# A change to a kernel

A Trainium2 kernel in Tile for eight cores. Each change is traced through the code before it is run; then its result is given, and at the end why.

## The inputs

From the reference program:

~~~python
kernel_name = 'mk_seq_preln_d2_jaxref_r8_0decce'
~~~

The reference program's inputs, by name, type and shape, before any split over the cores:

~~~text
L0_attn_x: bfloat16 [8, 512, 128]
L0_attn_w_qkv: bfloat16 [384, 128]
L0_attn_w_proj: bfloat16 [128, 128]
L0_attn_b_proj: bfloat16 [128]
L0_ffn_Wr: bfloat16 [128, 8]
L0_ffn_br: bfloat16 [8]
L0_ffn_W1: bfloat16 [8, 128, 128]
L0_ffn_b1: bfloat16 [8, 128]
L0_ffn_W2: bfloat16 [8, 128, 128]
L0_ffn_b2: bfloat16 [8, 128]
L1_attn_Wq: bfloat16 [128, 128]
L1_attn_bq: bfloat16 [128]
L1_attn_Wk: bfloat16 [128, 128]
L1_attn_bk: bfloat16 [128]
L1_attn_Wv: bfloat16 [128, 128]
L1_attn_bv: bfloat16 [128]
L1_attn_Wo: bfloat16 [128, 128]
L1_attn_bo: bfloat16 [128]
L1_ffn_w_gate: bfloat16 [352, 128]
L1_ffn_w_up: bfloat16 [352, 128]
L1_ffn_w_down: bfloat16 [128, 352]
~~~

## The kernel

This version passes the check below.

~~~python
import concourse.bass as bass
import concourse.tile as tile
from concourse import mybir
from concourse.masks import make_identity
from concourse.kernels.custom_comms.mesh import tile_mesh_allgather_device
F32 = mybir.dt.float32
BF = mybir.dt.bfloat16
F16 = mybir.dt.float16
I32 = mybir.dt.int32
ALU = mybir.AluOpType
ACTF = mybir.ActivationFunctionType
AX = mybir.AxisListType
P = 128
NT = 4
H = 16
HD = 8
E = 8
CAP = 512.0
EPS = 1e-5
FFI = 352
ICH = [(0, 128), (128, 128), (256, 96)]
BIG = 1.0e30
XBIAS = 10.5
CMARGIN = 1.02
MAGIC = 1.5 * 2.0**22
ALL = [list(range(8))]
def input_shard_spec():
    return {"L0_attn_x": (("core_a", "core_b", "hbm"), None, None)}
class K:
    pass
def bcast_rows(ap, n):
    return ap.unsqueeze(0).to_broadcast([n, ap.shape[0]]) if hasattr(ap, "to_broadcast") else ap
def kernel(tc, ins, outs):
    nc = tc.nc
    out = outs[0]
    V, S, G, T = nc.vector, nc.scalar, nc.gpsimd, nc.tensor
    from contextlib import ExitStack
    es = ExitStack()
    with es:
        cst = es.enter_context(tc.sbuf_pool(name="cst", bufs=1))
        wk = es.enter_context(tc.sbuf_pool(name="wk", bufs=2))
        pp = es.enter_context(tc.sbuf_pool(name="pp", bufs=4))
        psS = es.enter_context(tc.psum_pool(name="psS", bufs=2))
        psO = es.enter_context(tc.psum_pool(name="psO", bufs=1))
        psM = es.enter_context(tc.psum_pool(name="psM", bufs=3))
        tail = [False]
        def mtile(shape, dt=F32):
            if tail[0]:
                return psS.tile(shape, dt, name="s", tag="s")
            return psM.tile(shape, dt, name="misc", tag="misc")
        x_bf = cst.tile([P, NT, P], BF, name="x_bf")
        nc.sync.dma_start(out=x_bf[:], in_=ins["L0_attn_x"][0].rearrange("(p t) c -> p t c", t=NT))
        wqkv = cst.tile([P, 3, P], BF, name="wqkv")
        nc.scalar.dma_start(out=wqkv[:], in_=ins["L0_attn_w_qkv"][:, :].rearrange("(k p) c -> p k c", p=P))
        def load_w(name, eng):
            t = cst.tile([P, P], BF, name="w_" + name)
            eng.dma_start(out=t[:], in_=ins[name][:, :])
            return t
        def bc_load(name, n, eng):
            t = cst.tile([P, n], BF, name="b_" + name)
            src = ins[name][:].unsqueeze(0).broadcast_to([P, n])
            eng.dma_start(out=t[:], in_=src)
            return t
        def col_load(name, eng):
            t = cst.tile([P, 1], BF, name="c_" + name)
            eng.dma_start(out=t[:], in_=ins[name][:].unsqueeze(1))
            return t
        wproj = load_w("L0_attn_w_proj", nc.sync)
        bproj = bc_load("L0_attn_b_proj", P, nc.sync)
        wr_bf = cst.tile([P, E], BF, name="wr_bf")
        nc.sync.dma_start(out=wr_bf[:], in_=ins["L0_ffn_Wr"][:, :])
        br_bc = bc_load("L0_ffn_br", E, nc.sync)
        w1 = cst.tile([P, E, P], BF, name="w1")
        nc.sync.dma_start(out=w1[:], in_=ins["L0_ffn_W1"][:, :, :].rearrange("e d f -> d e f"))
        w2 = cst.tile([P, E, P], BF, name="w2")
        nc.sync.dma_start(out=w2[:], in_=ins["L0_ffn_W2"][:, :, :].rearrange("e f d -> f e d"))
        b2pad = cst.tile([P, P], BF, name="b2pad")
        b1m = cst.tile([P, E, P], BF, name="b1m")
        b1t = cst.tile([2 * E, P], BF, name="b1t")
        nc.sync.dma_start(out=b1t[0:E, :], in_=ins["L0_ffn_b1"][:, :])
        nc.sync.dma_start(out=b1t[E : 2 * E, :], in_=ins["L0_ffn_b1"][:, :])
        wa = [load_w("L1_attn_" + n, nc.sync) for n in ("Wq", "Wk", "Wv", "Wo")]
        bv = bc_load("L1_attn_bv", P, nc.sync)
        bcol, bcols = [], []
        for i, n in enumerate(("L1_attn_bk", "L1_attn_bq")):
            tb = col_load(n, nc.sync)
            tf = cst.tile([P, 1], F32, name="bcol%d" % i)
            bcols.append((tf, tb))
            bcol.append(tf)
        bo = bc_load("L1_attn_bo", P, nc.sync)
        wgu = cst.tile([P, 2, 3, P], BF, name="wgu")
        zero_wgu = wgu[:].rearrange("p i k c -> p (i k c)").bitcast(F32)
        V.memset(zero_wgu, 0.0)
        for i, n in enumerate(("L1_ffn_w_gate", "L1_ffn_w_up")):
            nc.sync.dma_start(out=wgu[:, i, 0:2, :], in_=ins[n][0:256, :].rearrange("(k p) c -> p k c", p=P))
            nc.sync.dma_start(out=wgu[0:96, i, 2, :], in_=ins[n][256:352, :])
        wdn = cst.tile([P, FFI], BF, name="wdn")
        nc.sync.dma_start(out=wdn[:], in_=ins["L1_ffn_w_down"][:, :])
        def zero(eng, ap):
            ap = ap.bitcast(F32)
            if eng is S:
                S.activation(ap, zero1[:].broadcast_to([P, ap.shape[1]]), ACTF.Copy)
            else:
                eng.memset(ap, 0.0)
        S.preload_act_table_set("natural_log_exp_and_others")
        vaug = cst.tile([P, NT, H, 2 * HD + 1], BF, name="vaug")
        kz = cst.tile([P, H, NT * P], BF, name="kz")
        kzf = kz[:].rearrange("p h n -> p (h n)")
        ones_bf = cst.tile([P, P], BF, name="ones_bf")
        V.memset(ones_bf[:], 1.0)
        idb = cst.tile([P, P], BF, name="idb")
        V.memset(idb[:], 0.0)
        make_identity(nc, idb[:], nomemset=True)
        zero1 = cst.tile([P, 1], F32, name="zero1")
        V.memset(zero1[:], 0.0)
        onesf = cst.tile([P, P], F32, name="onesf")
        V.memset(onesf[:], 1.0)
        idf = cst.tile([P, P], F32, name="idf")
        G.tensor_copy(idf[:], idb[:])
        for g, eng in ((0, V), (1, S), (2, S)):
            zero(eng, kzf[:, g * 2048 : (g + 1) * 2048])
        hm = cst.tile([P, P], BF, name="hm")
        V.memset(hm[:], 0.0)
        hmf = cst.tile([P, H], F32, name="hmf")
        G.affine_select(hmf[:], onesf[:, 0:H], pattern=[[-HD, H]], compare_op=ALU.is_ge, fill=0.0, base=0, channel_multiplier=1)
        G.affine_select(hm[:, 0:H], hmf[:], pattern=[[HD, H]], compare_op=ALU.is_ge, fill=0.0, base=HD - 1, channel_multiplier=-1)
        rep = []
        for i, slots in enumerate(((0, 3, 2), (1, 2, 1), (0, 2, 1), (2, 3, 1))):
            r_ = cst.tile([P, 4, P], BF, name="rep%d" % i)
            zero(G, r_[:].rearrange("p g k -> p (g k)"))
            rv = r_[:].rearrange("p g (j r d) -> p (g j) r d", j=4, d=HD)
            nrep = len(range(*slots))
            V.tensor_copy(rv[:, :, slots[0] : slots[1] : slots[2], :], idb[:].rearrange("p (h d) -> p h d", d=HD).unsqueeze(2).broadcast_to([P, H, nrep, HD]))
            rep.append(r_)
        tmp4 = cst.tile([P, 4], F32, name="tmp4")
        one24 = cst.tile([P, 1], F32, name="one24")
        G.affine_select(tmp4[:], onesf[:, 0:4], pattern=[[-32, 4]], compare_op=ALU.is_equal, fill=0.0, base=-24, channel_multiplier=1)
        V.tensor_reduce(one24[:, 0:1], tmp4[:], axis=AX.X, op=ALU.add)
        cb = cst.tile([P, NT * P], BF, name="cb")
        zero(G, cb[:])
        sel = cst.tile([P, 2, 4, 4, 32], BF, name="sel")
        svs = []
        for i, sc_ in enumerate((HD**0.5, 128.0**0.5)):
            sv = cst.tile([P, 16], F32, name="sv%d" % i)
            V.memset(sv[:], -sc_)
            svs.append(sv)
        def build_sel(i):
            zero(G, sel[:, i].rearrange("p g j r -> p (g j r)"))
            G.affine_select(sel[:, i, :, :, 24], svs[i][:].rearrange("p (g j) -> p g j", g=4), pattern=[[-4, 4], [-1, 4]], compare_op=ALU.is_equal, fill=0.0, base=0, channel_multiplier=1)
        build_sel(0)
        zero(G, kzf[:, 3 * 2048 : 4 * 2048])
        V.memset(vaug[:, :, :, 2 * HD], 1.0)
        epsm = cst.tile([P, NT], F32, name="epsm")
        V.memset(epsm[:], -0.5)
        ohg = cst.tile([P, NT, P], BF, name="ohg")
        def transpose_w(src_ap, dst_ap, rows, eng):
            ps = mtile([P, P], BF)
            T.transpose(ps[: src_ap.shape[1], :rows], src_ap, idb[:rows, :rows])
            if eng is S:
                S.copy(dst_ap, ps[: src_ap.shape[1], :rows])
            else:
                eng.tensor_copy(dst_ap, ps[: src_ap.shape[1], :rows])
        wT = cst.tile([P, 8, P], BF, name="wT")
        for i in range(3):
            transpose_w(wqkv[:, i, :], wT[:, i, :], P, V if i != 1 else S)
        def late_constants():
            V.memset(ohg[:], 0.0)
            G.tensor_copy(wr[:], wr_bf[:])
            G.iota(revi[:], pattern=[[0, NT], [-1, E]], base=E, channel_multiplier=0, allow_small_or_imprecise_dtypes=True)
            zero(G, b2pad[:])
            nc.sync.dma_start(out=b2pad[0:E, :], in_=ins["L0_ffn_b2"][:, :])
            nc.sync.dma_start(out=b2pad[E : 2 * E, :], in_=ins["L0_ffn_b2"][:, :])
            G.tensor_copy(wpf[:, 0, :], wT[:, 3, :])
            zero(G, b1m[:].rearrange("p e f -> p (e f)"))
            G.tensor_copy(b1b[:], b1t[:].unsqueeze(1).broadcast_to([2 * E, E, P]))
            G.affine_select(b1m[0 : 2 * E, :, :], b1b[:], pattern=[[-1, E], [0, P]], compare_op=ALU.is_equal, fill=0.0, base=-E, channel_multiplier=1)
            G.affine_select(b1m[0:E, :, :], b1b[0:E], pattern=[[-1, E], [0, P]], compare_op=ALU.is_equal, fill=-BIG, base=0, channel_multiplier=1)
            G.tensor_copy(idh[:], idb[:])
            G.affine_select(tri_s[:], ones_bf[:], pattern=[[1, P]], compare_op=ALU.is_gt, fill=0.0, base=0, channel_multiplier=-1)
            G.affine_select(tri_i[:], ones_bf[:], pattern=[[1, P]], compare_op=ALU.is_ge, fill=0.0, base=0, channel_multiplier=-1)
            G.affine_select(rm[:], onesf[0:1, 0:1].unsqueeze(2).unsqueeze(3).broadcast_to([1, 8, 8, E]), pattern=[[1, 8], [-1, 8], [0, E]], compare_op=ALU.is_gt, fill=0.0, base=0, channel_multiplier=0)
            V.tensor_copy(rmm[:], rm[:, bass.ds(pid, 1), :, :].rearrange("p a b c -> p (a b) c"))
            build_sel(1)
            for tf, tb in bcols:
                G.tensor_copy(tf[:], tb[:])
        wr = cst.tile([P, E], F32, name="wr")
        revi = cst.tile([P, NT, E], F32, name="revi")
        b1b = cst.tile([2 * E, E, P], BF, name="b1b")
        idh = cst.tile([P, P], F16, name="idh")
        tri_s = cst.tile([P, P], BF, name="tri_s")
        tri_i = cst.tile([P, P], BF, name="tri_i")
        rm = cst.tile([1, 8, 8, E], F32, name="rm")
        rmm = cst.tile([1, 8, E], F32, name="rmm")
        wpf = cst.tile([P, 2, P], F32, name="wpf")
        pid = nc.vector.partition_id()
        def layernorm(xin, dst, ts, act=False):
            n = len(ts)
            st = wk.tile([P, NT, 6], F32, name="st")
            mv = wk.tile([P, NT, 2], F32, name="mv")
            ve = wk.tile([P, NT], F32, name="ve")
            rs = wk.tile([P, NT], F32, name="rs")
            for i, t in enumerate(ts):
                V.bn_stats(st[:, i, :], xin[:, t, :])
                V.bn_aggr(mv[:, i, :], st[:, i, :])
            if act:
                S.activation(ve[:, 0:n], mv[:, 0:n, 1], ACTF.Ln, bias=EPS)
                S.activation(rs[:, 0:n], ve[:, 0:n], ACTF.Exp, scale=-0.5)
            else:
                V.tensor_scalar(ve[:, 0:n], mv[:, 0:n, 1], EPS, None, op0=ALU.add)
                G.tensor_tensor(rs[:, 0:n], ve[:, 0:n], epsm[:, 0:n], op=ALU.pow)
            for i, t in enumerate(ts):
                V.tensor_scalar(dst[:, t, :], xin[:, t, :], mv[:, i, 0:1], rs[:, i : i + 1], op0=ALU.subtract, op1=ALU.mult)
        def xT_split(xn, xTh, xTl, ts):
            ps = mtile([P, NT, P])
            n = len(ts)
            for i, t in enumerate(ts):
                T.transpose(ps[:, i, :], xn[:, t, :], idf[:])
            src = ps[:, 0:n, :].rearrange("p a b -> p (a b)")
            sl = slice(ts[0] * P, (ts[-1] + 1) * P)
            S.copy(xTh[:, sl], src)
            V.tensor_tensor(xTl[:, sl], src, xTh[:, sl], op=ALU.subtract)
        def split(src, hi, lo, eng=None):
            if eng is S:
                S.copy(hi, src)
            else:
                V.tensor_copy(hi, src)
            V.tensor_tensor(lo, src, hi, op=ALU.subtract)
        q3 = cst.tile([P, 4, NT * P], BF, name="q3")
        fillers, late_fillers = [], []
        def attention(layer, xT, wrow, wkey, wv, bval, bc, scale, post):
            xTh, xTl = xT
            hi = [cst.tile([P, NT * P], BF, name="hi%d%d" % (layer, i)) for i in range(2)]
            lo = [cst.tile([P, NT * P], BF, name="lo%d%d" % (layer, i)) for i in range(2)]
            sq = [cst.tile([P, NT * P], BF, name="sq%d%d" % (layer, i)) for i in range(2)]
            pc = [mtile([P, NT * P]) for i in range(2)]
            pn = [psS.tile([P, 2, NT * P], F32, name="s", tag="s") for i in range(2)]
            for i, w in enumerate((wkey, wrow)):
                T.matmul(pc[i][:], lhsT=w, rhs=xTh[:], start=True, stop=False)
            for i, w in enumerate((wkey, wrow)):
                T.matmul(pc[i][:], lhsT=w, rhs=xTl[:], start=False, stop=True)
            for i in range(2):
                bias = {} if bc is None else {"bias": bc[1 - i][:, 0:1]}
                S.activation(sq[i][:], pc[i][:], ACTF.Square, **bias)
                T.matmul(pn[i][:, 0, :], lhsT=hm[:], rhs=sq[i][:], start=True, stop=True)
            def hilo(i):
                if bc is None:
                    if i == 1:
                        S.copy(hi[i][:], pc[i][:])
                    else:
                        V.tensor_copy(hi[i][:], pc[i][:])
                    V.tensor_tensor(lo[i][:], pc[i][:], hi[i][:], op=ALU.subtract)
                else:
                    b_ = bc[1 - i][:, 0:1]
                    if i == 1:
                        S.activation(hi[i][:], pc[i][:], ACTF.Identity, bias=b_)
                    else:
                        V.tensor_scalar(hi[i][:], pc[i][:], b_, None, op0=ALU.add)
                    V.scalar_tensor_tensor(lo[i][:], pc[i][:], b_, hi[i][:], op0=ALU.add, op1=ALU.subtract)
            hilo(0)
            k2 = wk.tile([H, 1], F32, name="k2")
            V.tensor_reduce(k2[:], pn[0][0:H, 0, :], axis=AX.X, op=ALU.max)
            V.tensor_scalar(k2[:], k2[:], (scale * CMARGIN) ** 2, 1e-12, op0=ALU.mult, op1=ALU.add)
            cl = wk.tile([H, NT * P], F32, name="cl")
            S.activation(cl[:], pn[1][0:H, 0, :], ACTF.Ln, scale=k2[:, 0:1], bias=1e-12)
            S.activation(cb[0:H, :], cl[:], ACTF.Exp, scale=0.5)
            hilo(1)
            def prep(g):
                ps = mtile([P, NT * P])
                T.matmul(ps[:], lhsT=rep[2][:, g, :], rhs=hi[0][:], start=True, stop=False)
                T.matmul(ps[:], lhsT=rep[3][:, g, :], rhs=lo[0][:], start=False, stop=True)
                k3 = wk.tile([P, NT * P], BF, name="k3")
                V.tensor_scalar(k3[:], ps[:], one24[:, 0:1], None, op0=ALU.add)
                for j in range(4):
                    dst, src = kz[32 * j : 32 * j + 32, 4 * g + j, :], k3[32 * j : 32 * j + 32, :]
                    if g >= 2:
                        nc.sync.dma_start(out=dst, in_=src)
                    elif g == 0 or j < 2:
                        V.tensor_copy(dst, src)
                    else:
                        G.tensor_copy(dst, src)
                ps = mtile([P, NT * P])
                T.matmul(ps[:], lhsT=rep[0][:, g, :], rhs=hi[1][:], start=True, stop=False)
                T.matmul(ps[:], lhsT=rep[1][:, g, :], rhs=lo[1][:], start=False, stop=False)
                T.matmul(ps[:], lhsT=sel[:, layer, g, :, :].rearrange("p j r -> p (j r)"), rhs=cb[:], start=False, stop=True)
                if g == 0:
                    S.copy(q3[:, g, :], ps[:])
                else:
                    V.tensor_copy(q3[:, g, :], ps[:])
            prep(0)
            psv = mtile([P, NT, P])
            for t in range(NT):
                T.matmul(psv[:, t, :], lhsT=xTh[:, t * P : (t + 1) * P], rhs=wv, start=True, stop=False)
                T.matmul(psv[:, t, :], lhsT=xTl[:, t * P : (t + 1) * P], rhs=wv, start=False, stop=True)
            vsrc = psv[:].rearrange("p t (h d) -> p (t h) d", h=H)
            va = vaug[:].rearrange("p t h d -> p (t h) d")
            if bval is not None:
                vf = wk.tile([P, NT, P], F32, name="vf")
                V.tensor_tensor(vf[:], psv[:], bval[:].unsqueeze(1).broadcast_to([P, NT, P]), op=ALU.add)
                vsrc = vf[:].rearrange("p t (h d) -> p (t h) d", h=H)
            split(vsrc, va[:, :, 0:HD], va[:, :, HD : 2 * HD])
            items = [(nb, hp) for nb in range(NT) for hp in range(H // 2)]
            O = {}
            def emit_s(nb, hp):
                s = psS.tile([P, 2, NT, P], F32, name="s")
                p = pp.tile([P, 2, NT, P], F16, name="p")
                with tc.high_priority():
                    for j in range(2):
                        h = hp * 2 + j
                        for mt in range(NT):
                            T.matmul(s[:, j, mt, :], lhsT=kz[:, h, mt * P : (mt + 1) * P], rhs=q3[:, h // 4, nb * P : (nb + 1) * P], start=True, stop=True)
                S.activation(p[:], s[:], ACTF.Exp, scale=scale, bias=XBIAS)
                return p
            def emit_pv(nb, hp, p):
                if hp == 0:
                    O[nb] = psO.tile([P, H, 2 * HD + 1], F32, name="o")
                for j in range(2):
                    h = hp * 2 + j
                    for mt in range(NT):
                        T.matmul(O[nb][:, h, :], lhsT=p[:, j, mt, :], rhs=vaug[:, mt, h, :], start=(mt == 0), stop=(mt == NT - 1))
            prev = None
            for k, it in enumerate(items):
                p = emit_s(*it)
                if k < 3:
                    prep(k + 1)
                if prev is not None:
                    emit_pv(*prev)
                    if prev[1] == H // 2 - 1:
                        post(prev[0], O[prev[0]])
                if k >= 3 and fillers:
                    fillers.pop(0)()
                if k >= 17 and late_fillers:
                    late_fillers.pop(0)()
                prev = (*it, p)
            emit_pv(*prev)
            tail[0] = True
            post(prev[0], O[prev[0]])
            tail[0] = False
        def att_proj(o, wp32):
            rec = wk.tile([P, H], F32, name="rec")
            u = wk.tile([P, H, HD], F32, name="u")
            with tc.high_priority():
                V.reciprocal(rec[:], o[:, :, 2 * HD])
                V.tensor_reduce(u[:], o[:, :, 0 : 2 * HD].rearrange("p h (r d) -> p h d r", r=2), axis=AX.X, op=ALU.add)
            a = wk.tile([P, H, HD], F32, name="a")
            V.tensor_tensor(a[:], u[:], rec[:].unsqueeze(2).broadcast_to([P, H, HD]), op=ALU.mult)
            ps = mtile([P, P])
            T.transpose(ps[:], a[:].rearrange("p h d -> p (h d)"), idf[:])
            aT = wk.tile([P, P], F32, name="aT")
            V.tensor_copy(aT[:], ps[:])
            pj = mtile([P, P])
            T.matmul(pj[:], lhsT=aT[:], rhs=wp32, start=True, stop=True)
            return pj
        xn0 = cst.tile([P, NT, P], F32, name="xn0")
        layernorm(x_bf, xn0, range(NT), act=True)
        xT0 = [cst.tile([P, NT * P], BF, name="xT0%d" % i) for i in range(2)]
        xT_split(xn0, xT0[0], xT0[1], list(range(NT)))
        xres0 = cst.tile([P, NT, P], F32, name="xres0")
        G.tensor_tensor(xres0[:], x_bf[:], bproj[:].unsqueeze(1).broadcast_to([P, NT, P]), op=ALU.add)
        x1 = cst.tile([P, NT, P], F32, name="x1")
        xn1 = cst.tile([P, NT, P], F32, name="xn1")
        oh = cst.tile([P, NT, E], BF, name="oh")
        ysb = cst.tile([P, NT, P], F32, name="ysb")
        def post0(nb, o):
            pj = att_proj(o, wpf[:, 0, :])
            V.tensor_tensor(x1[:, nb, :], pj[:], xres0[:, nb, :], op=ALU.add)
            layernorm(x1, xn1, [nb])
            pt = mtile([P, P])
            T.transpose(pt[:], xn1[:, nb, :], idf[:])
            xTf = wk.tile([P, P], F32, name="xTf")
            xTb = wk.tile([P, 2, P], BF, name="xTb")
            V.tensor_copy(xTf[:], pt[:])
            (S.copy if nb == NT - 1 else G.tensor_copy)(xTb[:, 0, :], xTf[:])
            G.tensor_tensor(xTb[:, 1, :], xTf[:], xTb[:, 0, :], op=ALU.subtract)
            pl = mtile([P, E])
            T.matmul(pl[:], lhsT=xTf[:], rhs=wr[:], start=True, stop=True)
            lg = wk.tile([P, E], F32, name="lg")
            V.tensor_tensor(lg[:], pl[:], br_bc[:], op=ALU.add)
            mx = wk.tile([P, 1], F32, name="mx")
            V.tensor_reduce(mx[:], lg[:], axis=AX.X, op=ALU.max)
            nmx = wk.tile([P, 1], F32, name="nmx")
            V.tensor_scalar(nmx[:], mx[:], -1.0, None, op0=ALU.mult)
            el = wk.tile([P, E], F32, name="el")
            ssum = wk.tile([P, 1], F32, name="ssum")
            S.activation(el[:], lg[:], ACTF.Exp, bias=nmx[:, 0:1], accum_out=ssum[:])
            key = wk.tile([P, E], F32, name="key")
            V.scalar_tensor_tensor(key[:], lg[:], mx[:, 0:1], revi[:, 0, :], op0=ALU.is_equal, op1=ALU.mult)
            km = wk.tile([P, 1], F32, name="km")
            V.tensor_reduce(km[:], key[:], axis=AX.X, op=ALU.max)
            V.tensor_scalar(oh[:, nb, :], key[:], km[:, 0:1], None, op0=ALU.is_equal)
            if nb == NT - 1:
                exchange()
            V.tensor_scalar(ohg[:, nb, 0:E], oh[:, nb, :], ssum[:, 0:1], None, op0=ALU.mult)
            V.scalar_tensor_tensor(ohg[:, nb, E : 2 * E], oh[:, nb, :], ssum[:, 0:1], ohg[:, nb, 0:E], op0=ALU.mult, op1=ALU.subtract)
            g2 = wk.tile([P, 1], F32, name="g2")
            g1 = wk.tile([P, 1], F32, name="g1")
            V.reciprocal(g1[:], ssum[:])
            V.tensor_tensor(g2[:], g1[:], g1[:], op=ALU.mult)
            pg = mtile([P, P], BF)
            T.transpose(pg[:], ohg[:, nb, :], idb[:])
            ogT = wk.tile([P, P], BF, name="ogT")
            V.tensor_copy(ogT[:], pg[:])
            hsb = wk.tile([P, 2, E, P], BF, name="hsb")
            for half in range(2):
                ph = mtile([P, 4, P])
                for j in range(4):
                    e = half * 4 + j
                    T.matmul(ph[:, j, :], lhsT=w1[:, e, :], rhs=xTb[:, 0, :], start=True, stop=False)
                    T.matmul(ph[:, j, :], lhsT=w1[:, e, :], rhs=xTb[:, 1, :], start=False, stop=False)
                    T.matmul(ph[:, j, :], lhsT=b1m[:, e, :], rhs=ogT[:], start=False, stop=True)
                hs = slice(half * 4, half * 4 + 4)
                if nb == NT - 1:
                    S.activation(hsb[:, 0, hs, :], ph[:], ACTF.Relu)
                else:
                    V.tensor_scalar(hsb[:, 0, hs, :], ph[:], 0.0, None, op0=ALU.max)
                V.scalar_tensor_tensor(hsb[:, 1, hs, :], ph[:], 0.0, hsb[:, 0, hs, :], op0=ALU.max, op1=ALU.subtract)
            py = mtile([P, P])
            T.matmul(py[:], lhsT=ogT[:], rhs=b2pad[:], start=True, stop=False)
            for i in range(2):
                for e in range(E):
                    T.matmul(py[:], lhsT=hsb[:, i, e, :], rhs=w2[:, e, :], start=False, stop=(i == 1 and e == E - 1))
            V.tensor_scalar(ysb[:, nb, :], py[:], g2[:, 0:1], None, op0=ALU.mult)
        transpose_w(wproj[:], wT[:, 3, :], P, V)
        late_constants()
        for i in range(4):
            fillers.append(lambda i=i: transpose_w(wa[i][:], wT[:, 4 + i, :], P, V))
        fillers.append(lambda: G.tensor_copy(wpf[:, 1, :], wT[:, 7, :]))
        def fp4(src3, dst3, nblk, rows, pool, tag, X=V):
            am = pool.tile([P, nblk], F32, name=tag + "am")
            sc = pool.tile([P, nblk], F32, name=tag + "sc")
            iv = pool.tile([P, nblk], F32, name=tag + "iv")
            a = pool.tile([P, nblk, 16], F32, name=tag + "a")
            e = pool.tile([P, nblk, 16], F32, name=tag + "e")
            r = slice(0, rows)
            V.tensor_reduce(am[r], src3, axis=AX.X, op=ALU.max, apply_absolute_value=True)
            V.tensor_scalar(sc[r], am[r], 1.0 / 6.0, 1e-12, op0=ALU.mult, op1=ALU.max)
            V.reciprocal(iv[r], sc[r])
            V.tensor_scalar(iv[r], iv[r], 1.0 - 2.0**-20, None, op0=ALU.mult)
            X.tensor_tensor(a[r], src3, iv[r].unsqueeze(2).broadcast_to([rows, nblk, 16]), op=ALU.mult)
            af = a[:].rearrange("p b k -> p (b k)")
            ef = e[:].rearrange("p b k -> p (b k)")
            V.tensor_scalar(ef[r].bitcast(I32), af[r].bitcast(I32), 0x7F800000, None, op0=ALU.bitwise_and)
            V.tensor_scalar(ef[r], ef[r], 1.0, MAGIC, op0=ALU.max, op1=ALU.mult)
            X.tensor_tensor(af[r], ef[r], af[r], op=ALU.add)
            X.tensor_tensor(af[r], af[r], ef[r], op=ALU.subtract)
            X.tensor_tensor(dst3, a[r], sc[r].unsqueeze(2).broadcast_to([rows, nblk, 16]), op=ALU.mult)
        wguq = cst.tile([P, 6, P], F32, name="wguq")
        wdnq = cst.tile([P, FFI], F32, name="wdnq")
        wguT = cst.tile([P, 2, 2, FFI], BF, name="wguT")
        wdT = cst.tile([P, 2, 3, P], BF, name="wdT")
        hls = {}
        def hilo_w(key, src_ap, rows):
            n = src_ap.shape[1]
            hl = cst.tile([P, 2, P], BF, name="hl%d" % key)
            G.tensor_copy(hl[:rows, 0, :n], src_ap)
            G.tensor_tensor(hl[:rows, 1, :n], src_ap, hl[:rows, 0, :n], op=ALU.subtract)
            hls[key] = hl
        def transpose_split(key, dst, rows, n):
            hl = hls[key]
            ps = mtile([P, 2, P], BF)
            for i in range(2):
                T.transpose(ps[:n, i, :rows], hl[:rows, i, :n], idb[:rows, :rows])
            V.tensor_copy(dst, ps[:n, :, :rows])
        for i in range(2):
            for k, (o0, n) in enumerate(ICH):
                fillers.append(lambda i=i, k=k, n=n: fp4(wgu[:n, i, k, :].rearrange("p (b s) -> p b s", s=16), wguq[:n, i * 3 + k, :].rearrange("p (b s) -> p b s", s=16), 8, n, wk, "qg", G))
                fillers.append(lambda i=i, k=k, n=n: hilo_w(i * 3 + k, wguq[:n, i * 3 + k, :], n))
                late_fillers.append(lambda i=i, k=k, o0=o0, n=n: transpose_split(i * 3 + k, wguT[:, :, i, o0 : o0 + n], n, P))
        for k, (o0, n) in enumerate(ICH):
            fillers.append(lambda o0=o0, n=n: fp4(wdn[:, o0 : o0 + n].rearrange("p (b s) -> p b s", s=16), wdnq[:, o0 : o0 + n].rearrange("p (b s) -> p b s", s=16), n // 16, P, wk, "qd%d" % n, G))
            fillers.append(lambda k=k, o0=o0, n=n: hilo_w(6 + k, wdnq[:, o0 : o0 + n], P))
            late_fillers.append(lambda k=k, o0=o0, n=n: transpose_split(6 + k, wdT[:n, :, k, :], P, n))
        cnt = cst.tile([1, E], F32, name="cnt")
        call = cst.tile([1, 8, E], F32, name="call")
        def exchange():
            pcn = mtile([P, E])
            for t in range(NT):
                T.matmul(pcn[:], lhsT=ones_bf[:], rhs=oh[:, t, :], start=(t == 0), stop=(t == NT - 1))
            V.tensor_copy(cnt[:], pcn[0:1, :])
            tile_mesh_allgather_device(tc, call[:], cnt[:], "R p f -> S p R f", replica_groups=ALL)
        attention(0, xT0, wT[:, 0, :], wT[:, 1, :], wT[:, 2, :], None, None, HD**-0.5, post0)
        while fillers + late_fillers:
            (fillers or late_fillers).pop(0)()
        wc = cst.tile([1, 8, E], F32, name="wc")
        V.tensor_tensor(wc[:], call[:], rmm[:], op=ALU.mult)
        bs = cst.tile([1, E], F32, name="bs")
        V.tensor_reduce(bs[:], wc[:].rearrange("p r e -> p e r"), axis=AX.X, op=ALU.add)
        bsb = cst.tile([P, NT, E], BF, name="bsb")
        ppos = mtile([P, NT, E])
        pb = mtile([P, E])
        T.matmul(pb[:], lhsT=onesf[0:1, :], rhs=bs[:], start=True, stop=True)
        base = cst.tile([P, E], F32, name="base")
        V.tensor_copy(base[:], pb[:])
        for t in range(NT):
            for u in range(NT):
                T.matmul(ppos[:, t, :], lhsT=(tri_i if u <= t else tri_s)[:], rhs=oh[:, u, :], start=(u == 0), stop=(u == NT - 1))
        pos = cst.tile([P, NT, E], F32, name="pos")
        V.tensor_tensor(pos[:], ppos[:], base[:].unsqueeze(1).broadcast_to([P, NT, E]), op=ALU.add)
        V.tensor_tensor(pos[:], pos[:], oh[:], op=ALU.mult)
        keep = cst.tile([P, NT], F32, name="keep")
        V.tensor_reduce(keep[:], pos[:], axis=AX.X, op=ALU.add)
        V.tensor_scalar(keep[:], keep[:], CAP, None, op0=ALU.is_lt)
        x2 = cst.tile([P, NT, P], F32, name="x2")
        xn2 = cst.tile([P, NT, P], F32, name="xn2")
        xT2 = [cst.tile([P, NT * P], BF, name="xT2%d" % i) for i in range(2)]
        for t in range(NT):
            V.scalar_tensor_tensor(x2[:, t, :], ysb[:, t, :], keep[:, t : t + 1], x1[:, t, :], op0=ALU.mult, op1=ALU.add)
        layernorm(x2, xn2, range(NT), act=True)
        xT_split(xn2, xT2[0], xT2[1], list(range(NT)))
        xres2 = cst.tile([P, NT, P], F32, name="xres2")
        G.tensor_tensor(xres2[:], x2[:], bo[:].unsqueeze(1).broadcast_to([P, NT, P]), op=ALU.add)
        x3 = cst.tile([P, NT, P], F32, name="x3")
        xn3 = cst.tile([P, NT, P], F32, name="xn3")
        res = cst.tile([P, NT, P], BF, name="res")
        def post1(nb, o):
            pj = att_proj(o, wpf[:, 1, :])
            V.tensor_tensor(x3[:, nb, :], pj[:], xres2[:, nb, :], op=ALU.add)
            layernorm(x3, xn3, [nb])
            xq = wk.tile([P, P], F16, name="xq")
            fp4(xn3[:, nb, :].rearrange("p (b s) -> p b s", s=16), xq[:].rearrange("p (b s) -> p b s", s=16), 8, P, wk, "qx")
            ps = mtile([P, P], F16)
            T.transpose(ps[:], xq[:], idh[:])
            xqT = wk.tile([P, P], F16, name="xqT")
            V.tensor_copy(xqT[:], ps[:])
            pgt = mtile([P, FFI])
            for i in range(2):
                T.matmul(pgt[:], lhsT=xqT[:], rhs=wguT[:, i, 0, :], start=(i == 0), stop=(i == 1))
            pup = mtile([P, FFI])
            for i in range(2):
                T.matmul(pup[:], lhsT=xqT[:], rhs=wguT[:, i, 1, :], start=(i == 0), stop=(i == 1))
            th = wk.tile([P, FFI], F32, name="th")
            S.activation(th[:], pgt[:], ACTF.Exp, scale=-1.0)
            V.tensor_scalar(th[:], th[:], 1.0e30, None, op0=ALU.min)
            S.activation(th[:], th[:], ACTF.Ln, bias=1.0)
            S.activation(th[:], th[:], ACTF.Exp, scale=-1.0)
            sg = wk.tile([P, FFI], F32, name="sg")
            V.tensor_tensor(sg[:], th[:], pgt[:], op=ALU.mult)
            hh = wk.tile([P, FFI], F32, name="hh")
            V.tensor_tensor(hh[:], sg[:], pup[:], op=ALU.mult)
            hq = wk.tile([P, FFI], BF, name="hq")
            fp4(hh[:].rearrange("p (b s) -> p b s", s=16), hq[:].rearrange("p (b s) -> p b s", s=16), 22, P, wk, "qh")
            pht = mtile([P, 3, P], BF)
            for k, (o0, n) in enumerate(ICH):
                T.transpose(pht[:n, k, :], hq[:, o0 : o0 + n], idb[:])
            hqT = wk.tile([P, 3, P], BF, name="hqT")
            V.tensor_copy(hqT[:, 0:2, :], pht[:, 0:2, :])
            V.tensor_copy(hqT[0:96, 2, :], pht[0:96, 2, :])
            pd = mtile([P, P])
            for k, (o0, n) in enumerate(ICH):
                for i in range(2):
                    T.matmul(pd[:], lhsT=hqT[:n, k, :], rhs=wdT[:n, i, k, :], start=(k == 0 and i == 0), stop=(k == 2 and i == 1))
            V.tensor_tensor(res[:, nb, :], pd[:], x3[:, nb, :], op=ALU.add)
        attention(1, xT2, wT[:, 5, :], wT[:, 4, :], wT[:, 6, :], bv, bcol, float(1.0 / (128.0**0.5)), post1)
        gat = cst.tile([P, 8, NT * P], BF, name="gat")
        tile_mesh_allgather_device(tc, gat[:], res[:].rearrange("p t c -> p (t c)"), "R p f -> S p R f", replica_groups=ALL)
        nc.sync.dma_start(out=out[:, :, :].rearrange("r (p t) c -> p r (t c)", t=NT), in_=gat[:])
~~~

## The check

Each version is built for the chip and then run in the instruction-level simulator with its race detector on. The run must end, and the outputs must be finite and agree with the reference within bounds. A version can fail by a data race, a semaphore race, a deadlock, NaN or inf, wrong values, a read of memory that it has not written, or a refusal by the build. The simulator fills memory that was never written with NaN and refuses most reads of bytes that still belong to an earlier tile. Tile gives a tile its slot at its first write; tiles of one tag take their slots in the order in which the code first writes them, while other ready work may be reordered; a deadlock over slots is found when the kernel is built. The race detector takes semaphore waits and drains, with what follows from them, as order. Queue order serves between TensorE's matmuls and transposes, except in the row-tile case below; on another engine it does not order a compute instruction's write after an earlier compute instruction's read, whatever the distance. It also counts as data races, when nothing orders them, two engines on one PSUM bank and 32-partition quadrant, reads included; two matmuls from different row tiles of one tiling mode into one bank and quadrant; and two Pool instructions in which different Q7 cores both read or both write the same 16 partitions, the cores being counted from each operand's start partition. A wait on an engine's compute instruction covers its earlier compute instructions. Most reads of SBUF or PSUM bytes last written under another tensor's name are refused, padding included.

## Change 1, to the kernel above

~~~diff
--- before.py
+++ after.py
@@ -25,7 +25,8 @@
 MAGIC = 1.5 * 2.0**22
 ALL = [list(range(8))]
 def input_shard_spec():
-    return {"L0_attn_x": (("core_a", "core_b", "hbm"), None, None)}
+    c = ("core_a", "core_b", "hbm")
+    return {"L0_attn_x": (c, None, None), "L1_ffn_w_gate": (c, None), "L1_ffn_w_up": (c, None), "L1_ffn_w_down": (c, None)}
 class K:
     pass
 def bcast_rows(ap, n):
@@ -42,11 +43,14 @@
         pp = es.enter_context(tc.sbuf_pool(name="pp", bufs=4))
         psS = es.enter_context(tc.psum_pool(name="psS", bufs=2))
         psO = es.enter_context(tc.psum_pool(name="psO", bufs=1))
-        psM = es.enter_context(tc.psum_pool(name="psM", bufs=3))
+        psM = es.enter_context(tc.psum_pool(name="psM", bufs=2))
+        psA = es.enter_context(tc.psum_pool(name="psA", bufs=1))
         tail = [False]
-        def mtile(shape, dt=F32):
+        def mtile(shape, dt=F32, early=False):
             if tail[0]:
                 return psS.tile(shape, dt, name="s", tag="s")
+            if early:
+                return psA.tile(shape, dt, name="early", tag="early")
             return psM.tile(shape, dt, name="misc", tag="misc")
         x_bf = cst.tile([P, NT, P], BF, name="x_bf")
         nc.sync.dma_start(out=x_bf[:], in_=ins["L0_attn_x"][0].rearrange("(p t) c -> p t c", t=NT))
@@ -88,13 +92,11 @@
             bcols.append((tf, tb))
             bcol.append(tf)
         bo = bc_load("L1_attn_bo", P, nc.sync)
-        wgu = cst.tile([P, 2, 3, P], BF, name="wgu")
-        zero_wgu = wgu[:].rearrange("p i k c -> p (i k c)").bitcast(F32)
-        V.memset(zero_wgu, 0.0)
+        wgu = cst.tile([P, P], BF, name="wgu")
+        G.memset(wgu[:].bitcast(F32), 0.0)
         for i, n in enumerate(("L1_ffn_w_gate", "L1_ffn_w_up")):
-            nc.sync.dma_start(out=wgu[:, i, 0:2, :], in_=ins[n][0:256, :].rearrange("(k p) c -> p k c", p=P))
-            nc.sync.dma_start(out=wgu[0:96, i, 2, :], in_=ins[n][256:352, :])
-        wdn = cst.tile([P, FFI], BF, name="wdn")
+            nc.sync.dma_start(out=wgu[44 * i : 44 * i + 44, :], in_=ins[n][:, :])
+        wdn = cst.tile([16, FFI], BF, name="wdn")
         nc.sync.dma_start(out=wdn[:], in_=ins["L1_ffn_w_down"][:, :])
         def zero(eng, ap):
             ap = ap.bitcast(F32)
@@ -272,12 +274,10 @@
                 V.tensor_scalar(k3[:], ps[:], one24[:, 0:1], None, op0=ALU.add)
                 for j in range(4):
                     dst, src = kz[32 * j : 32 * j + 32, 4 * g + j, :], k3[32 * j : 32 * j + 32, :]
-                    if g >= 2:
+                    if g >= 1:
                         nc.sync.dma_start(out=dst, in_=src)
-                    elif g == 0 or j < 2:
+                    else:
                         V.tensor_copy(dst, src)
-                    else:
-                        G.tensor_copy(dst, src)
                 ps = mtile([P, NT * P])
                 T.matmul(ps[:], lhsT=rep[0][:, g, :], rhs=hi[1][:], start=True, stop=False)
                 T.matmul(ps[:], lhsT=rep[1][:, g, :], rhs=lo[1][:], start=False, stop=False)
@@ -328,7 +328,7 @@
                         post(prev[0], O[prev[0]])
                 if k >= 3 and fillers:
                     fillers.pop(0)()
-                if k >= 17 and late_fillers:
+                if k >= 12 and late_fillers:
                     late_fillers.pop(0)()
                 prev = (*it, p)
             emit_pv(*prev)
@@ -343,11 +343,11 @@
                 V.tensor_reduce(u[:], o[:, :, 0 : 2 * HD].rearrange("p h (r d) -> p h d r", r=2), axis=AX.X, op=ALU.add)
             a = wk.tile([P, H, HD], F32, name="a")
             V.tensor_tensor(a[:], u[:], rec[:].unsqueeze(2).broadcast_to([P, H, HD]), op=ALU.mult)
-            ps = mtile([P, P])
+            ps = mtile([P, P], early=True)
             T.transpose(ps[:], a[:].rearrange("p h d -> p (h d)"), idf[:])
             aT = wk.tile([P, P], F32, name="aT")
             V.tensor_copy(aT[:], ps[:])
-            pj = mtile([P, P])
+            pj = mtile([P, P], early=True)
             T.matmul(pj[:], lhsT=aT[:], rhs=wp32, start=True, stop=True)
             return pj
         xn0 = cst.tile([P, NT, P], F32, name="xn0")
@@ -364,14 +364,14 @@
             pj = att_proj(o, wpf[:, 0, :])
             V.tensor_tensor(x1[:, nb, :], pj[:], xres0[:, nb, :], op=ALU.add)
             layernorm(x1, xn1, [nb])
-            pt = mtile([P, P])
+            pt = mtile([P, P], early=True)
             T.transpose(pt[:], xn1[:, nb, :], idf[:])
             xTf = wk.tile([P, P], F32, name="xTf")
             xTb = wk.tile([P, 2, P], BF, name="xTb")
             V.tensor_copy(xTf[:], pt[:])
             (S.copy if nb == NT - 1 else G.tensor_copy)(xTb[:, 0, :], xTf[:])
             G.tensor_tensor(xTb[:, 1, :], xTf[:], xTb[:, 0, :], op=ALU.subtract)
-            pl = mtile([P, E])
+            pl = mtile([P, E], early=True)
             T.matmul(pl[:], lhsT=xTf[:], rhs=wr[:], start=True, stop=True)
             lg = wk.tile([P, E], F32, name="lg")
             V.tensor_tensor(lg[:], pl[:], br_bc[:], op=ALU.add)
@@ -395,7 +395,7 @@
             g1 = wk.tile([P, 1], F32, name="g1")
             V.reciprocal(g1[:], ssum[:])
             V.tensor_tensor(g2[:], g1[:], g1[:], op=ALU.mult)
-            pg = mtile([P, P], BF)
+            pg = mtile([P, P], BF, early=True)
             T.transpose(pg[:], ohg[:, nb, :], idb[:])
             ogT = wk.tile([P, P], BF, name="ogT")
             V.tensor_copy(ogT[:], pg[:])
@@ -408,10 +408,7 @@
                     T.matmul(ph[:, j, :], lhsT=w1[:, e, :], rhs=xTb[:, 1, :], start=False, stop=False)
                     T.matmul(ph[:, j, :], lhsT=b1m[:, e, :], rhs=ogT[:], start=False, stop=True)
                 hs = slice(half * 4, half * 4 + 4)
-                if nb == NT - 1:
-                    S.activation(hsb[:, 0, hs, :], ph[:], ACTF.Relu)
-                else:
-                    V.tensor_scalar(hsb[:, 0, hs, :], ph[:], 0.0, None, op0=ALU.max)
+                S.activation(hsb[:, 0, hs, :], ph[:], ACTF.Relu)
                 V.scalar_tensor_tensor(hsb[:, 1, hs, :], ph[:], 0.0, hsb[:, 0, hs, :], op0=ALU.max, op1=ALU.subtract)
             py = mtile([P, P])
             T.matmul(py[:], lhsT=ogT[:], rhs=b2pad[:], start=True, stop=False)
@@ -424,7 +421,7 @@
         for i in range(4):
             fillers.append(lambda i=i: transpose_w(wa[i][:], wT[:, 4 + i, :], P, V))
         fillers.append(lambda: G.tensor_copy(wpf[:, 1, :], wT[:, 7, :]))
-        def fp4(src3, dst3, nblk, rows, pool, tag, X=V):
+        def fp4(src3, dst3, nblk, rows, pool, tag, X=V, mixed=False):
             am = pool.tile([P, nblk], F32, name=tag + "am")
             sc = pool.tile([P, nblk], F32, name=tag + "sc")
             iv = pool.tile([P, nblk], F32, name=tag + "iv")
@@ -435,44 +432,55 @@
             V.tensor_scalar(sc[r], am[r], 1.0 / 6.0, 1e-12, op0=ALU.mult, op1=ALU.max)
             V.reciprocal(iv[r], sc[r])
             V.tensor_scalar(iv[r], iv[r], 1.0 - 2.0**-20, None, op0=ALU.mult)
-            X.tensor_tensor(a[r], src3, iv[r].unsqueeze(2).broadcast_to([rows, nblk, 16]), op=ALU.mult)
+            (V if mixed else X).tensor_tensor(a[r], src3, iv[r].unsqueeze(2).broadcast_to([rows, nblk, 16]), op=ALU.mult)
             af = a[:].rearrange("p b k -> p (b k)")
             ef = e[:].rearrange("p b k -> p (b k)")
+            Y = V if mixed else X
             V.tensor_scalar(ef[r].bitcast(I32), af[r].bitcast(I32), 0x7F800000, None, op0=ALU.bitwise_and)
             V.tensor_scalar(ef[r], ef[r], 1.0, MAGIC, op0=ALU.max, op1=ALU.mult)
-            X.tensor_tensor(af[r], ef[r], af[r], op=ALU.add)
-            X.tensor_tensor(af[r], af[r], ef[r], op=ALU.subtract)
+            Y.tensor_tensor(af[r], ef[r], af[r], op=ALU.add)
+            Y.tensor_tensor(af[r], af[r], ef[r], op=ALU.subtract)
             X.tensor_tensor(dst3, a[r], sc[r].unsqueeze(2).broadcast_to([rows, nblk, 16]), op=ALU.mult)
-        wguq = cst.tile([P, 6, P], F32, name="wguq")
-        wdnq = cst.tile([P, FFI], F32, name="wdnq")
-        wguT = cst.tile([P, 2, 2, FFI], BF, name="wguT")
-        wdT = cst.tile([P, 2, 3, P], BF, name="wdT")
-        hls = {}
-        def hilo_w(key, src_ap, rows):
-            n = src_ap.shape[1]
-            hl = cst.tile([P, 2, P], BF, name="hl%d" % key)
-            G.tensor_copy(hl[:rows, 0, :n], src_ap)
-            G.tensor_tensor(hl[:rows, 1, :n], src_ap, hl[:rows, 0, :n], op=ALU.subtract)
-            hls[key] = hl
-        def transpose_split(key, dst, rows, n):
-            hl = hls[key]
-            ps = mtile([P, 2, P], BF)
+        GU, DN = 88, 48
+        snd = cst.tile([P, 2 * GU + 2 * DN], BF, name="snd")
+        wall = cst.tile([P, 8, 2 * GU + 2 * DN], BF, name="wall")
+        wq_ = [cst.tile([P, P], F32, name="wguq"), cst.tile([16, FFI], F32, name="wdnq")]
+        whl = [cst.tile([P, 2, P], BF, name="whl0"), cst.tile([P, 2, FFI], BF, name="whl1")]
+        zero(G, whl[1][:].rearrange("p a b -> p (a b)"))
+        def quant_w(i):
+            src, rows, nblk = ((wgu, P, 8), (wdn, 16, 22))[i]
+            fp4(src[:].rearrange("p (b s) -> p b s", s=16), wq_[i][:].rearrange("p (b s) -> p b s", s=16), nblk, rows, cst, "qw%d" % i, G)
+        def split_w(i):
+            rows = (P, 16)[i]
+            split(wq_[i][:], whl[i][:rows, 0, :], whl[i][:rows, 1, :])
+        def transpose_gu():
+            zero(V, snd[:])
+            ps = mtile([P, 2, P], BF, early=True)
             for i in range(2):
-                T.transpose(ps[:n, i, :rows], hl[:rows, i, :n], idb[:rows, :rows])
-            V.tensor_copy(dst, ps[:n, :, :rows])
+                T.transpose(ps[:, i, :], whl[0][:, i, :], idb[:])
+            V.tensor_copy(snd[:, 0 : 2 * GU].rearrange("p (a b) -> p a b", a=2), ps[:, :, 0:GU])
+        def transpose_dn():
+            ps = mtile([P, 2, 3, P], BF, early=True)
+            for i in range(2):
+                for k, (o0, n) in enumerate(ICH):
+                    T.transpose(ps[:n, i, k, :], whl[1][:, i, o0 : o0 + n], idb[:])
+            dst = snd[:, 2 * GU :].rearrange("p (a k b) -> p a k b", a=2, k=3)
+            V.tensor_copy(dst[:, :, 0:2, :], ps[:, :, 0:2, 0:16])
+            V.tensor_copy(dst[0:96, :, 2, :], ps[0:96, :, 2, 0:16])
+        def gather_w():
+            tile_mesh_allgather_device(tc, wall[:], snd[:], "R p f -> S p R f", replica_groups=ALL)
         for i in range(2):
-            for k, (o0, n) in enumerate(ICH):
-                fillers.append(lambda i=i, k=k, n=n: fp4(wgu[:n, i, k, :].rearrange("p (b s) -> p b s", s=16), wguq[:n, i * 3 + k, :].rearrange("p (b s) -> p b s", s=16), 8, n, wk, "qg", G))
-                fillers.append(lambda i=i, k=k, n=n: hilo_w(i * 3 + k, wguq[:n, i * 3 + k, :], n))
-                late_fillers.append(lambda i=i, k=k, o0=o0, n=n: transpose_split(i * 3 + k, wguT[:, :, i, o0 : o0 + n], n, P))
-        for k, (o0, n) in enumerate(ICH):
-            fillers.append(lambda o0=o0, n=n: fp4(wdn[:, o0 : o0 + n].rearrange("p (b s) -> p b s", s=16), wdnq[:, o0 : o0 + n].rearrange("p (b s) -> p b s", s=16), n // 16, P, wk, "qd%d" % n, G))
-            fillers.append(lambda k=k, o0=o0, n=n: hilo_w(6 + k, wdnq[:, o0 : o0 + n], P))
-            late_fillers.append(lambda k=k, o0=o0, n=n: transpose_split(6 + k, wdT[:n, :, k, :], P, n))
+            fillers.append(lambda i=i: quant_w(i))
+            fillers.append(lambda i=i: split_w(i))
+        late_fillers += [transpose_gu, transpose_dn, gather_w]
+        def w_gu(i, hl):
+            return wall[:, :, hl * GU + 44 * i : hl * GU + 44 * i + 44]
+        def w_dn(k, n, hl):
+            return wall[:n, :, 2 * GU + hl * DN + 16 * k : 2 * GU + hl * DN + 16 * k + 16]
         cnt = cst.tile([1, E], F32, name="cnt")
         call = cst.tile([1, 8, E], F32, name="call")
         def exchange():
-            pcn = mtile([P, E])
+            pcn = mtile([P, E], early=True)
             for t in range(NT):
                 T.matmul(pcn[:], lhsT=ones_bf[:], rhs=oh[:, t, :], start=(t == 0), stop=(t == NT - 1))
             V.tensor_copy(cnt[:], pcn[0:1, :])
@@ -516,17 +524,17 @@
             V.tensor_tensor(x3[:, nb, :], pj[:], xres2[:, nb, :], op=ALU.add)
             layernorm(x3, xn3, [nb])
             xq = wk.tile([P, P], F16, name="xq")
-            fp4(xn3[:, nb, :].rearrange("p (b s) -> p b s", s=16), xq[:].rearrange("p (b s) -> p b s", s=16), 8, P, wk, "qx")
-            ps = mtile([P, P], F16)
+            fp4(xn3[:, nb, :].rearrange("p (b s) -> p b s", s=16), xq[:].rearrange("p (b s) -> p b s", s=16), 8, P, wk, "qx", V if nb == NT - 1 else G, True)
+            ps = mtile([P, P], F16, early=True)
             T.transpose(ps[:], xq[:], idh[:])
             xqT = wk.tile([P, P], F16, name="xqT")
             V.tensor_copy(xqT[:], ps[:])
             pgt = mtile([P, FFI])
             for i in range(2):
-                T.matmul(pgt[:], lhsT=xqT[:], rhs=wguT[:, i, 0, :], start=(i == 0), stop=(i == 1))
+                T.matmul(pgt[:].rearrange("p (r j) -> p r j", r=8), lhsT=xqT[:], rhs=w_gu(0, i), start=(i == 0), stop=(i == 1))
             pup = mtile([P, FFI])
             for i in range(2):
-                T.matmul(pup[:], lhsT=xqT[:], rhs=wguT[:, i, 1, :], start=(i == 0), stop=(i == 1))
+                T.matmul(pup[:].rearrange("p (r j) -> p r j", r=8), lhsT=xqT[:], rhs=w_gu(1, i), start=(i == 0), stop=(i == 1))
             th = wk.tile([P, FFI], F32, name="th")
             S.activation(th[:], pgt[:], ACTF.Exp, scale=-1.0)
             V.tensor_scalar(th[:], th[:], 1.0e30, None, op0=ALU.min)
@@ -537,7 +545,7 @@
             hh = wk.tile([P, FFI], F32, name="hh")
             V.tensor_tensor(hh[:], sg[:], pup[:], op=ALU.mult)
             hq = wk.tile([P, FFI], BF, name="hq")
-            fp4(hh[:].rearrange("p (b s) -> p b s", s=16), hq[:].rearrange("p (b s) -> p b s", s=16), 22, P, wk, "qh")
+            fp4(hh[:].rearrange("p (b s) -> p b s", s=16), hq[:].rearrange("p (b s) -> p b s", s=16), 22, P, wk, "qh", V if nb == NT - 1 else G, True)
             pht = mtile([P, 3, P], BF)
             for k, (o0, n) in enumerate(ICH):
                 T.transpose(pht[:n, k, :], hq[:, o0 : o0 + n], idb[:])
@@ -547,7 +555,7 @@
             pd = mtile([P, P])
             for k, (o0, n) in enumerate(ICH):
                 for i in range(2):
-                    T.matmul(pd[:], lhsT=hqT[:n, k, :], rhs=wdT[:n, i, k, :], start=(k == 0 and i == 0), stop=(k == 2 and i == 1))
+                    T.matmul(pd[:].rearrange("p (r j) -> p r j", r=8), lhsT=hqT[:n, k, :], rhs=w_dn(k, n, i), start=(k == 0 and i == 0), stop=(k == 2 and i == 1))
             V.tensor_tensor(res[:, nb, :], pd[:], x3[:, nb, :], op=ALU.add)
         attention(1, xT2, wT[:, 5, :], wT[:, 4, :], wT[:, 6, :], bv, bcol, float(1.0 / (128.0**0.5)), post1)
         gat = cst.tile([P, 8, NT * P], BF, name="gat")
~~~

### Trace

1. The hunks, in order.
 - `input_shard_spec`: `L1_ffn_w_gate`, `L1_ffn_w_up` and `L1_ffn_w_down` are split on axis 0.
 - Pools: psM goes from 3 to 2 slots; psA is added (1 slot, tag `early`); `mtile` gains `early`.
 - `wgu` becomes [128,128], zeroed on Pool and loaded as two 44-row pieces; `wdn` becomes [16,352].
 - `prep`: kz copies for g>=1 all go by sync DMA.
 - `late_fillers` start at k>=12.
 - `att_proj`, `post0`, `exchange` and one `post1` tile move to `early`.
 - Relu of `ph` runs on ScalarE for every nb.
 - `fp4` gains `mixed`.
 - The weight block is rewritten: `wq_`, `whl`, `snd`, `wall`, `quant_w`, `split_w`, `transpose_gu`, `transpose_dn`, `gather_w`.
 - `post1` matmuls read `w_gu` and `w_dn`.

2. Shards. x has spec `(c, None, None)` and is read as `[0]`, a [512,128] block. By the same rule gate and up give 352/8 = 44 rows each, and down 128/8 = 16 rows. Both loads fit: `wgu[44 * i : 44 * i + 44, :]` fills partitions 0-43 and 44-87, and `wdn` takes [16,352]. Does shard index equal gather rank? The final `gat` gathers by rank into out's `r` from x sharded on the same axes, so the order already has to match.

3. PSUM space. psS: [2,512] F32 is 4 KiB, 2 banks, times 2 slots = 4. psO: 16*17*4 = 1088 B, 1 bank. psM 2, psA 1. The total is 8 of 8. The largest early tile, `[P, 2, 3, P]` BF, is 1536 B, one bank.

4. Can psA with one slot deadlock? In `post0` the early tiles are `ps`, `pj`, `pt`, `pl`, `pg`. `ps` is last read by the copy to `aT`, which `pj` needs anyway; `pj` is read by the x1 add, ahead of `pt`; `pt` is read only by the copy to `xTf`, ahead of `pl`; `pl` is read by the `lg` add, ahead of `pg`. No early tile is held while its reader needs another. `pcn` arises only at nb=3, where `tail[0]` is True and psS serves. `transpose_gu` and `transpose_dn` each fill one tile, then copy it out with nothing else needed.

5. Can psM with two slots deadlock? `pc[0]` and `pc[1]` take both. Their readers are the Square activations and `hilo(0)`, `hilo(1)`, which need only psS tiles (`pn`), and all come before prep's `ps`. In `post0`, `ph` half 0 and half 1 take the two, and `py` takes half 0's slot once its ScalarE and VectorE readers finish; those need no PSUM. In `post1`, `pgt` is live until `sg` and `pup` until `hh`; the th/sg/hh chain allocates no PSUM, then `pht` and `pd` follow. At the layer boundary `pb` and `ppos` fill two slots and are read without a third. No hold-and-wait cycle appears.

6. Filler order. `fillers` holds 4 transposes, 1 copy, then quant 0, split 0, quant 1, split 1: nine entries. One pops per k from k=3, so k=3..11 empties it, with split 1 at k=11. `late_fillers` pops gu at k=12, dn at 13, gather at 14. Each producer is traced before its consumer.

7. Are the padding rows finite? `wgu` rows 88-127 are zero: am = 0, sc = 1e-12, iv about 1e12, a = 0. The masked exponent is 0, max 1 times MAGIC; (MAGIC + 0) - MAGIC = 0, output 0. For down, `rows` is 16, and every operand uses `[r]` or a 16-row tile. `split_w` reads `wq_[0][:]`, all 128 rows written, and `wq_[1][:]`, which has exactly 16. Here no unwritten byte is touched.

8. `whl[1]`: only rows 0-15 get data, yet the transpose reads all 128 of `whl[1][:, i, o0 : o0 + n]`. `zero(G, whl[1][:]...)` covers [128, 704 BF] as 352 F32 first, and Tile orders it before the split's writes.

9. `transpose_gu`. `ps[c, i, row]` is copied for columns 0:88 into `snd[:, 0:176]` as (2,88). `w_gu(i, hl)` starts at hl*88 + 44*i with 44 columns per rank: gate at 0 and 88, up at 44 and 132. The result [128,8,44] matches `pgt` viewed as 8x44 = 352, and r*44+j is the global row. hl 0 and 1 sum hi and lo as before.

10. `transpose_dn`. `ps[:n, i, k, :]` holds [n,128]; columns 0:16 are real. `snd[:, 176:]` has 96 columns = 2*3*16. Are partitions 96-127 of k=2 undefined? `zero(V, snd[:])` inside `transpose_gu` wrote all 272 columns earlier, and the PSUM read is limited to `ps[0:96, :, 2, 0:16]`. `w_dn` begins at 176 + hl*48 + 16k, giving [n,8,16] against `pd` as 8x16 = 128. Layout agrees, hi and lo both. The transposes write whole 128-column contiguous runs, which avoids the half-word trouble that the Trainium skill's PSUM page describes for 2-byte transposes.

11. Quantization blocks. Gate blocks run along 128 columns (8 per row), down along 352 (22 per row). Row sharding cuts no block, and the old chunks 128, 128, 96 were multiples of 16, so the values are identical.

12. `mixed`. V makes `a`, masks, adds and subtracts; Pool performs only the last multiply when nb < 3. Its operands are SBUF tiles starting at partition 0, so each Q7 core keeps its own partitions. Pool never sees PSUM: `src3` is xn3 or hh, both in SBUF anyway. Tile supplies the V-to-Pool waits.

13. Relu on ScalarE reads `ph` and writes `hsb` hi; the VectorE lo step reads that same hi, so the two engines are ordered on the bank. `ph` half 1 lies in another slot.

14. kz by DMA for g=1: `k3` has two slots and the DMA's read holds the slot. Heads 4-7 are first used at item k=2, while `prep(1)` is traced at k=0. In layer 1 the kz rewrite waits on earlier matmul reads through Tile's tracking. The removed Pool copies drop Pool operands starting at partitions 64 and 96.

15. The gather. `wall` [128,8,272] and `snd` [128,272] have the same form as `gat` and `res`. `wall` has its own cst name and no earlier tenant or reader, so an early arrival from a faster core overwrites nothing live. The helper's semaphore lines are not printed; the kernel already calls it twice, and now three times. There is no DMA transpose to meet its remote writes. SBUF shrinks overall: wguT, wdT, nine `hl` tiles, most of wgu and wguq go, against wall 4352 B and a few KiB.

16. Weighing: no fault was found. The riskiest new access is `post1` reading all of `wall`, including padding. The lines `zero(V, snd[:])` and `zero(G, whl[1][:]...)` close it, with the slices of steps 9 and 10 matching exactly. Residual doubt lies in the unseen gather helper. The forecast is a pass.

Verdict before the run: it passes the check (chance of passing: 84 in 100).

### Result

The version passed the check.

## Why change 1 passed

A near version produced NaN or inf:

~~~text
concourse.bass_interp.WorkerFailure: Worker process crashed during simulation: 1 (exit code 1), 2 (exit code 1), 3 (exit code 1), 4 (exit code 1), 5 (exit code 1), 6 (exit code 1), 7 (exit code 1), 8 (exit code 1)
Worker 1 raised bass_rust.NonfiniteError: early_755 has 8192 nan elements, 100%
(The other workers' errors are in this exception's `raised`, and on stderr.)
~~~

From that version to this one (the hunks that bear on the fault; 6 others are left out):

~~~diff
--- before.py
+++ after.py
@@ -330,5 +329,5 @@
                 if k >= 3 and fillers:
                     fillers.pop(0)()
-                if k >= 9 and late_fillers:
+                if k >= 12 and late_fillers:
                     late_fillers.pop(0)()
                 prev = (*it, p)
@@ -437,36 +433,39 @@
             V.reciprocal(iv[r], sc[r])
             V.tensor_scalar(iv[r], iv[r], 1.0 - 2.0**-20, None, op0=ALU.mult)
-            X.tensor_tensor(a[r], src3, iv[r].unsqueeze(2).broadcast_to([rows, nblk, 16]), op=ALU.mult)
+            (V if mixed else X).tensor_tensor(a[r], src3, iv[r].unsqueeze(2).broadcast_to([rows, nblk, 16]), op=ALU.mult)
             af = a[:].rearrange("p b k -> p (b k)")
             ef = e[:].rearrange("p b k -> p (b k)")
+            Y = V if mixed else X
             V.tensor_scalar(ef[r].bitcast(I32), af[r].bitcast(I32), 0x7F800000, None, op0=ALU.bitwise_and)
             V.tensor_scalar(ef[r], ef[r], 1.0, MAGIC, op0=ALU.max, op1=ALU.mult)
-            X.tensor_tensor(af[r], ef[r], af[r], op=ALU.add)
-            X.tensor_tensor(af[r], af[r], ef[r], op=ALU.subtract)
+            Y.tensor_tensor(af[r], ef[r], af[r], op=ALU.add)
+            Y.tensor_tensor(af[r], af[r], ef[r], op=ALU.subtract)
             X.tensor_tensor(dst3, a[r], sc[r].unsqueeze(2).broadcast_to([rows, nblk, 16]), op=ALU.mult)
         GU, DN = 88, 48
         snd = cst.tile([P, 2 * GU + 2 * DN], BF, name="snd")
         wall = cst.tile([P, 8, 2 * GU + 2 * DN], BF, name="wall")
-        wq_ = [cst.tile([88, P], F32, name="wguq"), cst.tile([16, FFI], F32, name="wdnq")]
-        whl = [cst.tile([88, 2, P], BF, name="whl0"), cst.tile([16, 2, FFI], BF, name="whl1")]
+        wq_ = [cst.tile([P, P], F32, name="wguq"), cst.tile([16, FFI], F32, name="wdnq")]
+        whl = [cst.tile([P, 2, P], BF, name="whl0"), cst.tile([P, 2, FFI], BF, name="whl1")]
+        zero(G, whl[1][:].rearrange("p a b -> p (a b)"))
         def quant_w(i):
-            src, rows, nblk = ((wgu, 88, 8), (wdn, 16, 22))[i]
-            fp4(src[:].rearrange("p (b s) -> p b s", s=16), wq_[i][:].rearrange("p (b s) -> p b s", s=16), nblk, rows, cst, "qw%d" % i)
+            src, rows, nblk = ((wgu, P, 8), (wdn, 16, 22))[i]
+            fp4(src[:].rearrange("p (b s) -> p b s", s=16), wq_[i][:].rearrange("p (b s) -> p b s", s=16), nblk, rows, cst, "qw%d" % i, G)
         def split_w(i):
-            split(wq_[i][:], whl[i][:, 0, :], whl[i][:, 1, :])
+            rows = (P, 16)[i]
+            split(wq_[i][:], whl[i][:rows, 0, :], whl[i][:rows, 1, :])
         def transpose_gu():
             zero(V, snd[:])
-            ps = mtile([P, 2, GU], BF, early=True)
+            ps = mtile([P, 2, P], BF, early=True)
             for i in range(2):
-                T.transpose(ps[:, i, :], whl[0][:, i, :], idb[:88, :88])
-            V.tensor_copy(snd[:, 0 : 2 * GU].rearrange("p (a b) -> p a b", a=2), ps[:, :, :])
+                T.transpose(ps[:, i, :], whl[0][:, i, :], idb[:])
+            V.tensor_copy(snd[:, 0 : 2 * GU].rearrange("p (a b) -> p a b", a=2), ps[:, :, 0:GU])
         def transpose_dn():
-            ps = mtile([P, 2, DN], BF, early=True)
+            ps = mtile([P, 2, 3, P], BF, early=True)
             for i in range(2):
                 for k, (o0, n) in enumerate(ICH):
-                    T.transpose(ps[:n, i, 16 * k : 16 * k + 16], whl[1][:, i, o0 : o0 + n], idb[:16, :16])
-            dst = snd[:, 2 * GU :].rearrange("p (a b) -> p a b", a=2)
-            V.tensor_copy(dst[:, :, 0:32], ps[:, :, 0:32])
-            V.tensor_copy(dst[0:96, :, 32:48], ps[0:96, :, 32:48])
+                    T.transpose(ps[:n, i, k, :], whl[1][:, i, o0 : o0 + n], idb[:])
+            dst = snd[:, 2 * GU :].rearrange("p (a k b) -> p a k b", a=2, k=3)
+            V.tensor_copy(dst[:, :, 0:2, :], ps[:, :, 0:2, 0:16])
+            V.tensor_copy(dst[0:96, :, 2, :], ps[0:96, :, 2, 0:16])
         def gather_w():
             tile_mesh_allgather_device(tc, wall[:], snd[:], "R p f -> S p R f", replica_groups=ALL)
~~~

The place most easily broken is the order of two queues. `fillers` has nine entries (four transposes, one copy, `quant_w` and `split_w` twice). One pops per item from k=3, so `split_w(1)`, the writer of the first 16 rows of `whl[1]`, is traced at k=11. `if k >= 12 and late_fillers:` then traces `transpose_gu`, `transpose_dn` and `gather_w` at k=12, 13 and 14.

The near version had `k >= 9`. `transpose_gu` at k=9 still followed `split_w(0)`, popped just before it. At k=10 the pops were `quant_w(1)` and then `transpose_dn`, which read a `whl[1]` that nothing had written; `split_w(1)` came at k=11. Tile takes dependencies from traced order, so no later write could feed that read.

The rule comes from the check: memory never written is NaN. The message fits: 8192 is 128 x 2 x 32, the slice `ps[:, :, 0:32]` of the `early` tile that the first copy in the near version's `transpose_dn` reads, and all of it is NaN.

The passing version also has `zero(G, whl[1]...)`, which keeps rows 16 to 127 finite for the full-height transpose. With that line and the old threshold, the down weights would be read as zeros: finite but wrong (not run).

On a chip. No chip run of this version is shown, and a pass in the simulator leaves that open.

The trace in hindsight. The forecast was right. Step 6 decided it: "nine entries", split 1 at k=11, "late_fillers pops gu at k=12, dn at 13". The count holds, and moving the threshold back to 9 puts dn at k=10, ahead of its writer. Step 8 closes the remaining unwritten rows.

Step 16 is false in "reading all of wall, including padding". `w_dn` slices `wall[:n, ...]` with n = 96 for k=2, so partitions 96 to 127 of those columns are never read by a matmul. The zero rows of `whl[1]` land in `ps` columns 16 to 127, which are not copied to `snd`.

The pass settles, for the simulator, step 15's doubt about the unseen gather helper and the slot arguments of steps 4 and 5.

To carry over. When work is split over two popped lists with separate start indices, write out which entry pops at each trip and check that every producer is traced before its consumer, since Tile orders a read only after writes traced before it.
